# A change to a kernel

A Trainium2 kernel in Tile. Each change is traced through the code before it is run; then its result is given, and at the end why.

## The kernel

This version passes the check below. Parts that the changes do not touch are left out, as marked.

~~~python
from contextlib import ExitStack
import concourse.bass as bass
import concourse.tile as tile
from concourse import mybir
from concourse.masks import make_identity
from concourse._compat import with_exitstack
F32 = mybir.dt.float32
F32R = mybir.dt.float32r
I32 = mybir.dt.int32
F16 = mybir.dt.float16
PSC = 32768.0
BF16 = mybir.dt.bfloat16
AF = mybir.ActivationFunctionType
OP = mybir.AluOpType
AX = mybir.AxisListType
N, D, NT, KT, NP = 384, 1024, 3, 8, 8
E = 6528
EC = E // 128
CELLS = N * N
EPS = 1e-5
@with_exitstack
def gnn_kernel(ctx: ExitStack, tc: tile.TileContext, x, edges, erows, etw, wq, wk, wv, wiq, wik, wiv, wo,
               bcol, bo, out):
    nc = tc.nc
    const = ctx.enter_context(tc.tile_pool(name="const", bufs=1))
    big = ctx.enter_context(tc.tile_pool(name="big", bufs=1))
    wpool = ctx.enter_context(tc.tile_pool(name="wpool", bufs=4))
    work = ctx.enter_context(tc.tile_pool(name="work", bufs=2))
    psum = ctx.enter_context(tc.tile_pool(name="psum", bufs=2, space=bass.MemoryType.PSUM))
    dram = ctx.enter_context(tc.tile_pool(name="dram", bufs=1, space=bass.MemoryType.DRAM))
    ctx.enter_context(tc.manual_schedule())
    EB = 6
    WARM = (20, 6, 0)
    NTAB, RNG = 3, EC // 3
    JI = [0, 1, 3, 5, 8, 11, 14, RNG]
    DETECTS = (0, 3, 6, 2, 2, 2, 4, 4, 4, 2, 2, 2, 2, 2, 2, 2)
    ACT, DVE, POOL, SP = nc.scalar, nc.vector, nc.gpsimd, nc.sync
    def bank(tag):
        return psum.tile([128, 512], F32, tag=tag, name=tag, bufs={"g": 3, "a": 1, "s": 4}[tag])
    def home(tag, dtype=F32, n=KT * N):
        return big.tile([128, n], dtype, tag=tag, name=tag)
    chunks = [(n, m) for n in ("v", "q", "k") for m in range(8)]
    chunks += [("iv", j) for j in range(8)]
    for p in range(8):
        chunks += [("iq", p), ("ik", p)]
    chunks += [("o", k) for k in range(8)]
    NCH = len(chunks)
    W = {"v": wv, "q": wq, "k": wk, "iq": wiq, "ik": wik, "iv": wiv, "o": wo}
    units = [[0], [1], [2], [3], [4, 5], [6, 7]] + [[c, c + 1] for c in range(8, 32, 2)]
    unit_of = {c: i for i, u in enumerate(units) for c in u}
    WO = NCH - 8
    raw, whl = {}, {}
    def load(w):
        if w < NCH:
            n, m = chunks[w]
            raw[w] = wpool.tile([128, D], F32, tag="raw", name="raw", bufs=8)
            SP.dma_start(raw[w], W[n][m])
    cols = const.tile([128, 200], F32, name="cols")
    ncol = [0]
    def col(n=1):
        c = ncol[0]
        ncol[0] += n
        return cols[:, c:c + n]
    l1 = const.tile([128, 56], F32, name="l1")
    l1h = l1.bitcast(BF16).rearrange("p (c two) -> p c two", two=2)[:, :, 1]
    t_u, u_u, e_u, pw = col(18), col(18), col(18), col(4)
    u_g = {n: col() for n in ("iq", "ik", "o")}
    t_g = {n: col() for n in ("iq", "ik", "o")}
    def wscale(w):
        n = chunks[w][0]
        if n in u_g:
            return u_g[n]
        return u_u[:, unit_of[w]:unit_of[w] + 1]
    def planes_of(w):
        t = wpool.tile([128, 2, D], F16, tag="whl", name="whl", bufs=8)
        whl[w] = t[:, 0, :], t[:, 1, :]
    def hi(w, eng=None, c=slice(0, D)):
        if w < NCH:
            if w not in whl:
                planes_of(w)
            if eng is None:
                ACT.activation(whl[w][0][:, c], raw[w][:, c], AF.Copy, scale=wscale(w))
            else:
                eng.tensor_scalar(whl[w][0][:, c], raw[w][:, c], wscale(w), None, op0=OP.mult)
    def lo(w, eng=None, c=slice(0, D)):
        if w < NCH:
            (eng or DVE).scalar_tensor_tensor(whl[w][1][:, c], raw[w][:, c], wscale(w), whl[w][0][:, c],
                                              op0=OP.mult, op1=OP.subtract)
    def own_sum(c):
        planes_of(c)
        ACT.activation(whl[c][1].bitcast(BF16), raw[c], AF.Abs, accum_out=l1[:, c:c + 1])
    def pow2(dst, src, floor):
        DVE.tensor_scalar(dst.bitcast(I32), src.bitcast(I32), 0x7F800000, None, op0=OP.bitwise_and)
        DVE.tensor_scalar(dst, dst, floor, 2.0 ** -14, op0=OP.max, op1=OP.mult)
    def bound_mm(i):
        ps = bank("a" if i < 2 else "s")
        for j, c in enumerate(units[i]):
            nc.tensor.matmul(ps[:, 0:1], ones.to_broadcast([128, 128]), l1h[:, c:c + 1],
                             start=(j == 0), stop=(j == len(units[i]) - 1))
        return ps
    def bound_scale(i, ps):
        t, u, e = (a[:, i:i + 1] for a in (t_u, u_u, e_u))
        pow2(t, ps[:, 0:1], 1.0e-30)
        DVE.reciprocal(u, t)
        DVE.tensor_scalar(e, t, 2.0 ** -10, None, op0=OP.mult)
    scans = [(n, m) for n in ("iq", "ik", "o") for m in range(8)]
    sbuf = {}
    def scan_load(i):
        if 0 <= i < 24:
            n, m = scans[i]
            sbuf[i] = wpool.tile([128, D], F32, tag="scan", name="scan", bufs=3)
            SP.dma_start(sbuf[i], W[n][m])
    def scan_sum(i):
        if 0 <= i < 24:
            t = sbuf.pop(i)
            ACT.activation(t, t, AF.Abs, accum_out=l1[:, 32 + i:33 + i])
    xall = home("F", n=NT * D)
    xt = [xall[:, t * D:(t + 1) * D] for t in range(NT)]
    xna = home("D", n=NT * D)
    xn = [xna[:, t * D:(t + 1) * D] for t in range(NT)]
    ert = work.tile([128, N], F32, tag="e", name="er", bufs=EB)
    er = ert[:, :2 * EC].bitcast(I32)
    bc = const.tile([128, 48], F32, name="bc")
    ew = const.tile([128, 4], F32, name="ew")
    ed = const.tile([128, 3 * EC], I32, name="ed")
    SP.dma_start(ew, etw.partition_broadcast(128))
    for t in range(NT):
        if t == 2:
            load(0)
        SP.dma_start(xt[t], x[t * 128:(t + 1) * 128, :])
    SP.dma_start(er, erows)
    load(1)
    SP.dma_start(ed, edges)
    SP.dma_start(bc, bcol)
    for c in range(2, 7):
        load(c)
    ident = const.tile([128, 128], F32, name="ident")
    make_identity(nc, ident)
    upper = const.tile([128, 128], F32, name="upper")
    epsc, sq, dump, onec = (col() for _ in range(4))
    w8 = col(12)
    ones = onec.bitcast(BF16)[:, 0:1]
    EPSC = 2.0 ** -22
    DVE.memset(epsc, EPS * EPSC)
    ACT.activation(sq, epsc, AF.Exp)
    edge = const.tile([128, 4, EC], F32, name="edge")
# ... lines 147 to 149 left out
    tabs = [dram.tile([CELLS + 128, 1], F32, name=f"tab{g}") for g in range(NTAB)]
    ma = const.tile([128, NT, N], F32, name="ma")
    krow = dram.tile([EC, 128], F32, name="krow")
    zero = work.tile([128, N], F32, tag="e", name="zero", bufs=EB)
# ... lines 154 to 157 left out
        POOL.affine_select(upper, upper, pattern=[[1, 128]], compare_op=OP.is_gt, fill=0.0, base=0,
                           channel_multiplier=-1)
        POOL.iota(dump.bitcast(I32), pattern=[[0, 1]], base=CELLS, channel_multiplier=1)
        POOL.tensor_copy(w8[:, 8:9], dump.bitcast(I32))
        POOL.memset(zero, 0.0)
    def mask_fill():
        POOL.memset(ma, -3.0e38)
        for j in range(NT):
            POOL.tensor_scalar(ma[:, j, j * 128:(j + 1) * 128], ident, 3.0e38, -3.0e38, op0=OP.mult, op1=OP.add)
    def table_clear(g):
        SP.dma_start(tabs[g][:CELLS, :].rearrange("(j p m) o -> p j (m o)", p=128, m=N),
                     zero[:, None, :].to_broadcast([128, NT, N]))
    def mask_keys():
        POOL.tensor_copy(ed.bitcast(F32), ed)
        POOL.tensor_scalar(tmpe[:, 0, :], tmpe[:, 0, :], float(N), None, op0=OP.mult)
        POOL.tensor_tensor(key, tmpe[:, 0, :], tmpe[:, 1, :], OP.add)
    def softplus_a():
        DVE.tensor_scalar(w8[:, 0:4], ew, 0.0, None, op0=OP.max)
        DVE.scalar_tensor_tensor(w8[:, 4:8], ew, -1.0, ew, op0=OP.mult, op1=OP.min)
    def softplus_b():
        ACT.activation(w8[:, 4:8], w8[:, 4:8], AF.Exp)
        ACT.activation(w8[:, 4:8], w8[:, 4:8], AF.Ln, bias=1.0)
        ACT.activation(sq, epsc, AF.Sqrt)
    def softplus_c():
        DVE.tensor_tensor(w8[:, 4:8], w8[:, 4:8], w8[:, 0:4], OP.add)
        DVE.tensor_scalar(w8[:, 4:8], w8[:, 4:8], 8.0, 1.0e-37, op0=OP.mult, op1=OP.max)
# ... lines 184 to 189 left out
    krt = work.tile([128, N], F32, tag="e", name="kr", bufs=EB)
    kf = ert[:, :2 * EC]
    def key_rows():
        POOL.tensor_copy(kf, er)
        POOL.tensor_scalar(kf[:, :EC], kf[:, :EC], float(N), None, op0=OP.mult)
        POOL.tensor_tensor(krt[:, :EC], kf[:, :EC], kf[:, EC:], OP.add)
        SP.dma_start(krow.rearrange("c j -> (c j)").rearrange("(p e) -> p e", p=128), krt[:, :EC])
    rows = {}
    PA = 6
    sc_order = [r * RNG + j for j in range(RNG) for r in range(NTAB)]
    def parts(g):
        return [(r * RNG + g * PA, min(r * RNG + (g + 1) * PA, (r + 1) * RNG)) for r in range(NTAB)]
    krv = {}
    def key_load(g, s):
        if s == 0:
            krv[g] = work.tile([128, 2 * NT * N], F32, tag="pt", name="rows")
        c0, c1 = parts(g)[s]
# ... lines 207 to 210 left out
    def mask_base():
        for j in range(NT):
            d = work.tile([128, N], F32, tag="e", name="d", bufs=EB)
# ... lines 214 to 216 left out
    def mask_detect(c):
        jk = work.tile([128, 128], BF16, tag="junk", name="junk", bufs=2)
        DVE.scalar_tensor_tensor(jk, rows[c], key[:, c:c + 1], upper,
                                 op0=OP.is_equal, op1=OP.mult, accum_out=cnt[:, c:c + 1])
    def mask_index(j0, j1):
        k, n, i, t0 = (a.rearrange("p (r j) -> p r j", r=NTAB)[:, :, j0:j1] for a in (key, cnt, idx, tmpe[:, 0, :]))
        DVE.scalar_tensor_tensor(t0, n, 2.0 * CELLS, k, op0=OP.mult, op1=OP.add)
        DVE.tensor_scalar(i, t0, w8[:, 8:9], None, op0=OP.min)
# ... lines 225 to 238 left out
    def mask_load(g):
        assert nsc[0] == EC
        if g % 2 == 0:
            mbt["t"] = work.tile([128, 2, NT, N], F32, tag="pt", name="mbs")
        mbt[g] = mbt["t"][:, g % 2, :, :]
        POOL.dma_start(mbt[g], tabs[g][:CELLS, :].rearrange("(j p m) o -> p j (m o)", p=128, m=N))
    def mask_select(g):
        DVE.copy_predicated(ma, mbt[g].bitcast(I32), mbt[g])
    hT = home("A", F16, 2 * KT * N).rearrange("p (a k n) -> p a k n", a=2, k=KT)
    lnt = work.tile([128, N], F32, tag="e", name="lnt", bufs=EB)
    lps = {}
    def lcol(t, i, n=1):
        return lnt[:, 24 * t + i:24 * t + i + n]
    def ln_bn(t, h):
        DVE.bn_stats(lnt[:, 80 + 12 * t + 6 * h:86 + 12 * t + 6 * h], xt[t][:, h * 512:(h + 1) * 512])
    def ln_aggr(t):
        DVE.bn_aggr(lcol(t, 0, 2), lnt[:, 80 + 12 * t:92 + 12 * t].rearrange("p (a b) -> p a b", a=2))
        ACT.activation(lcol(t, 2), lcol(t, 1), AF.Sqrt, bias=epsc, scale=EPSC)
        POOL.tensor_scalar(lcol(t, 3), lcol(t, 1), EPSC, EPS * EPSC, op0=OP.mult, op1=OP.add)
    def ln_rstd(t):
        root, vq, inv, rstd = (lcol(t, i) for i in (2, 3, 4, 5))
        DVE.reciprocal(inv, root)
        DVE.scalar_tensor_tensor(root, vq, inv, root, op0=OP.mult, op1=OP.add)
        DVE.reciprocal(rstd, root)
        DVE.tensor_scalar(lcol(t, 6), lcol(t, 0), rstd, -1.0, op0=OP.mult, op1=OP.mult)
    def ln_norm(t, c0, c1, eng):
        src, dst = xt[t][:, c0:c1], xn[t][:, c0:c1]
        if eng is ACT:
            ACT.activation(dst, src, AF.Identity, bias=lcol(t, 6), scale=lcol(t, 5))
        else:
            eng.tensor_scalar(dst, src, lcol(t, 0), lcol(t, 5), op0=OP.subtract, op1=OP.mult)
    def ln_sub(t, c0, c1):
        POOL.tensor_tensor(xn[t][:, c0:c1], xt[t][:, c0:c1], lcol(t, 0).to_broadcast([128, c1 - c0]), OP.subtract)
    def ln_mul(t, c0, c1):
        POOL.tensor_tensor(xn[t][:, c0:c1], xn[t][:, c0:c1], lcol(t, 5).to_broadcast([128, c1 - c0]), OP.mult)
    def ln_turn(t, half):
        ps = lps[t, half] = bank("s" if t < 2 else "g")
# ... lines 276 to 278 left out
    def hblk(t, half, s):
        return hT[:, s, half * 4:half * 4 + 4, t * 128:(t + 1) * 128]
    def ln_hi(t, half, eng=ACT):
        ps = lps[t, half].rearrange("p (k n) -> p k n", k=4)
        if eng is ACT:
            ACT.activation(hblk(t, half, 0), ps, AF.Relu)
        else:
            eng.tensor_scalar(hblk(t, half, 0), ps, 0.0, None, op0=OP.max)
    def ln_lo(t, half):
        DVE.scalar_tensor_tensor(hblk(t, half, 1), lps[t, half].rearrange("p (k n) -> p k n", k=4), 0.0,
                                 hblk(t, half, 0), op0=OP.max, op1=OP.subtract)
    def warm(n):
        for i in range(n):
            ps = bank("g")
            nc.tensor.transpose(ps[:, :128], ident, ident)
# ... lines 294 to 327 left out
    lo(0, c=slice(0, 512))
# ... lines 329 to 331 left out
    lo(0, c=slice(512, D))
# ... lines 333 to 336 left out
    mask_keys()
    def mm3(ps, lhi, llo, rhi, rlo, first, last):
        nc.tensor.matmul(ps, lhi, rhi, start=first, stop=False)
        nc.tensor.matmul(ps, lhi, rlo, start=False, stop=False)
        nc.tensor.matmul(ps, llo, rhi, start=False, stop=last)
    def colmm(ps, w, src, k):
        h, l = whl[w]
        mm3(ps[:, :N], h[:, k * 128:(k + 1) * 128], l[:, k * 128:(k + 1) * 128],
            src[:, 0, k, :], src[:, 1, k, :], k == 0, k == KT - 1)
    def first_group(ps):
        def part(a, b, n0, n1):
            for k in range(KT):
                nc.tensor.matmul(ps[:, n0:n1], whl[0][a][:, k * 128:(k + 1) * 128], hT[:, b, k, n0:n1],
                                 start=(a == b == k == 0), stop=(a == 0 and b == 1 and k == KT - 1))
# ... lines 351 to 355 left out
        for t in range(2):
            for h in range(2):
                ln_lo(t, h)
        part(1, 0, 0, 256)
        own_sum(1)
        slot_pe(0, 2)
        part(0, 1, 0, 256)
        part(0, 0, 256, N)
        hi(1)
        lo(1)
        for h in range(2):
            ln_lo(2, h)
        part(1, 0, 256, N)
        slot_pe(0, 5)
        part(0, 1, 256, N)
    vkF = home("B").rearrange("p (k n) -> p k n", k=KT)
    vT = home("C", F16, 2 * KT * N).rearrange("p (a k n) -> p a k n", a=2, k=KT)
    qT = home("E", F16, 2 * KT * N).rearrange("p (a k n) -> p a k n", a=2, k=KT)
    fl = {"v": vkF, "k": vkF}
    pl = {"v": vT, "q": qT}
    BI = {"q": 0, "k": 1, "v": 2, "iq": 3, "ik": 4, "iv": 5}
    amax = {n: col(8) for n in "vqk"}
    top = {n: col() for n in "vqk"}
    t_x, u_x, B_x, a_x = ({n: col() for n in "vqk"} for _ in range(4))
    bsum = col(3)
    smx8 = col(8)
    ba = {"q": col(8), "k": col(8)}
    t_A, u_A, t_out, nscale, cc, smx = (col() for _ in range(6))
    sA, bA = col(8), col(8)
    def bias(n):
        return bc[:, BI[n] * 8:BI[n] * 8 + 8]
    def evict(n, m, w, ps):
        ACT.activation(fl[n][:, m, :], ps[:, :N], AF.Identity, bias=bias(n)[:, m:m + 1],
                       scale=e_u[:, unit_of[w]:unit_of[w] + 1])
    def absmax(n, m):
        (DVE if (n, m) in AMX else POOL).tensor_reduce(amax[n][:, m:m + 1], fl[n][:, m, :], axis=AX.X, op=OP.max, apply_absolute_value=True)
    AMX = {(n, m) for n in "vqk" for m in range(8)}
    def x_top(n):
        DVE.tensor_reduce(top[n], amax[n], axis=AX.X, op=OP.max)
    def x_turn(n):
        ps = bank("s")
        nc.tensor.transpose(ps[:, :128], top[n].to_broadcast([128, 128]), ident)
        return ps
    def x_scale(n, ps):
        DVE.tensor_reduce(top[n], ps[:, :128], axis=AX.X, op=OP.max)
        pow2(t_x[n], top[n], 1.0e-3)
        DVE.reciprocal(u_x[n], t_x[n])
    def x_hi(n, k):
        DVE.tensor_scalar(pl[n][:, 0, k, :], fl[n][:, k, :], u_x[n], None, op0=OP.mult)
    def x_lo(n, k):
        DVE.scalar_tensor_tensor(pl[n][:, 1, k, :], fl[n][:, k, :], u_x[n], pl[n][:, 0, k, :],
                                 op0=OP.mult, op1=OP.subtract)
    def bias_sums():
        for i, n in enumerate(("iq", "ik", "iv")):
            ACT.activation(smx8, bias(n), AF.Abs, accum_out=bsum[:, i:i + 1])
    def bias_mm():
        ps = bank("s")
        nc.tensor.matmul(ps[:, 0:3], ones.to_broadcast([128, 128]),
                         bsum.bitcast(BF16).rearrange("p (c two) -> p c two", two=2)[:, :, 1], start=True, stop=True)
        DVE.tensor_copy(bsum, ps[:, 0:3])
    def g_mm(n):
        i = 32 + 8 * ("iq", "ik", "o").index(n)
        ps = bank("s")
        nc.tensor.matmul(ps[:, 0:8], ones.to_broadcast([128, 128]), l1h[:, i:i + 8], start=True, stop=True)
        return ps
    def g_scale(n, ps):
        DVE.tensor_reduce(smx, ps[:, 0:8], axis=AX.X, op=OP.max)
        if n != "o":
            i = "qk".index(n[1])
            DVE.tensor_scalar(B_x[n[1]], u_x[n[1]], 2.0 ** -15, None, op0=OP.mult)
            DVE.scalar_tensor_tensor(smx, bsum[:, i:i + 1], B_x[n[1]], smx, op0=OP.mult, op1=OP.add)
        pow2(t_g[n], smx, 1.0e-30 if n == "o" else 1.0e-3)
        DVE.reciprocal(u_g[n], t_g[n])
        if n != "o":
            DVE.scalar_tensor_tensor(a_x[n[1]], u_x[n[1]], 2.0 ** -15, u_g[n], op0=OP.mult, op1=OP.mult)
            DVE.tensor_scalar(ba[n[1]], bias(n), a_x[n[1]], None, op0=OP.mult)
    def common_scale():
        DVE.tensor_tensor(cc, a_x["q"], a_x["k"], OP.mult)
        DVE.reciprocal(nscale, cc)
        DVE.tensor_scalar(nscale, nscale, -0.125, None, op0=OP.mult)
    def mask_scale(j):
        DVE.tensor_scalar(ma[:, j, :], ma[:, j, :], cc, -3.0e38, op0=OP.mult, op1=OP.max)
    U0 = unit_of[24]
    bob = {}
    def ao_scale():
        DVE.tensor_reduce(smx, t_u[:, U0:U0 + 4], axis=AX.X, op=OP.max)
        DVE.tensor_scalar(smx, smx, t_x["v"], 2.0 ** 30, op0=OP.mult, op1=OP.mult)
        DVE.tensor_tensor(smx, smx, bsum[:, 2:3], OP.add)
        pow2(t_A, smx, 1.0e-30)
        DVE.reciprocal(u_A, t_A)
        DVE.tensor_scalar(pw[:, 0:1], u_A, t_x["v"], None, op0=OP.mult)
        for i in range(2):
            DVE.tensor_scalar(sA[:, i:8:2], t_u[:, U0:U0 + 4], pw[:, 0:1], None, op0=OP.mult)
        DVE.tensor_scalar(bA, bias("iv"), u_A, None, op0=OP.mult)
    def out_scale():
        DVE.tensor_tensor(t_out, t_A, t_g["o"], OP.mult)
    own_at = {0: [2], 1: [3, 4], 2: [5, 6], 3: [7, 8], 4: [9]}
    hi_at = {1: [2], 2: [3], 3: [4, 5], 4: [6], 5: [7]}
    bnd_at = {(0, 2): 1, (0, 5): 2, (1, 5): 3, (2, 5): 4, (3, 5): 5, (5, 5): 6}
    for c in range(10, 32):
        own_at[c - 5] = [c]
    for c in range(8, 34):
        hi_at[c - 2] = [c]
    for i in range(7, len(units)):
        bnd_at[units[i][0] - 3, 5] = i
    SCAN0 = 8
    pend, post = [], []
    def flush(q):
        while q:
            q.pop(0)()
    def slot_head(w):
        flush(pend)
        for c in hi_at.get(w, []):
            hi(c)
        for c in own_at.get(w, []):
            own_sum(c)
        scan_sum(w - SCAN0)
        for c in hi_at.get(w, []):
            lo(c)
        flush(post)
        load(w + 7)
        scan_load(w - SCAN0 + 3)
    def slot_mid(w, k):
        if (w, k) in bnd_at:
            bound_scale(bnd_at[w, k], bound_mm(bnd_at[w, k]))
    X_AT = {9: "v", 17: "q", 25: "k"}
    PL_AT = {}
    for i in range(8):
        PL_AT.setdefault(11 + i, []).append(("v", i))
        for n, s in (("q", 19), ("k", 27)):
            PL_AT.setdefault(s + (0, 1, 2, 2, 3, 3, 4, 4)[i], []).append((n, i))
    def slot_extra(w):
        if w in X_AT:
            x_top(X_AT[w])
        for n, k in PL_AT.get(w, []):
            x_hi(n, k)
            x_lo(n, k)
        if w == 0:
            mask_values()
        if w == 12:
            ACT.activation(sq, epsc, AF.Exp)
        if w < NTAB:
            table_clear(w)
        if 3 <= w < 6:
            key_load(1, w - 3)
        if 9 <= w < 12:
            key_load(2, w - 9)
        if w == 13:
            mask_fill()
        if w == 16:
            mask_base()
        if w == 6:
            bias_sums()
        if w < 24:
            detects(DETECTS[w] if w < 16 else 2)
        if w >= 3:
            scatters(2)
        if w >= 29:
            mask_load(w - 29)
        if w == 29:
            bob["b"] = wpool.tile([128, D], F32, tag="scan", name="scan", bufs=3)
            SP.dma_start(bob["b"], bo.partition_broadcast(128))
        if w >= 31:
            for t in range(NT):
                POOL.tensor_tensor(xt[t], xt[t], bob["b"], OP.add)
    def slot_pe(w, k):
        slot_mid(w, k)
        if w == 7 and k == 3:
            bias_mm()
        if k == 1 and w - 1 in X_AT:
            x_scale(X_AT[w - 1], x_turn(X_AT[w - 1]))
        if k == 5 and w == 18:
            ps = g_mm("iq")
            post.append(lambda: g_scale("iq", ps))
        if k == 5 and w == 26:
            ps = g_mm("ik")
            post.append(lambda: g_scale("ik", ps))
            post.append(common_scale)
        if k == 5 and w == 28:
            post.append(ao_scale)
    w = 0
    for n in ("v", "q", "k"):
        if n == "q":
            fl["q"] = home("D").rearrange("p (k n) -> p k n", k=KT)
        for m in range(8):
            slot_head(w)
            slot_extra(w)
            ps = bank("g")
            if w == 0:
                first_group(ps)
            else:
                for k in range(KT):
                    colmm(ps, w, hT, k)
                    slot_pe(w, k)
            pend.append(lambda n=n, m=m, w=w, ps=ps: (evict(n, m, w, ps), absmax(n, m)))
            w += 1
    pl["k"] = home("A", F16, 2 * KT * N).rearrange("p (a k n) -> p a k n", a=2, k=KT)
    vhl = home("D", F16, NT * 2 * NP * 2 * 64).rearrange("p (t h s d) -> p t h s d", t=NT, h=2 * NP, s=2)
    def v2_evict(u, t, ps):
        a = ps[:, :256].rearrange("p (a b) -> p a b", a=4)
        h, l = (vhl[:, t, 4 * u:4 * u + 4, s, :] for s in range(2))
        ACT.activation(h, a, AF.Copy, scale=2.0 ** -15)
        DVE.scalar_tensor_tensor(l, a, 2.0 ** -15, h, op0=OP.mult, op1=OP.subtract)
    for u in range(4):
        for t in range(NT):
            ps = bank("g")
            for k in range(KT):
                if (t, k) in ((0, 0), (1, 4)):
                    slot_head(w + t)
                    slot_extra(w + t)
                h, l = (a[:, k % 4 * 256:k % 4 * 256 + 256] for a in whl[w + k // 4])
                mm3(ps[:, :256], vT[:, 0, k, t * 128:(t + 1) * 128], vT[:, 1, k, t * 128:(t + 1) * 128], h, l,
                    k == 0, k == KT - 1)
                if t != 1:
                    slot_pe(w + t // 2, k)
            pend.append(lambda u=u, t=t, ps=ps: v2_evict(u, t, ps))
            if t == 1:
                flush(pend)
        w += 2
    kT = pl["k"]
    aoT = home("B", F16, 2 * KT * N).rearrange("p (a k n) -> p a k n", a=2, k=KT)
    qk2 = {}
    gps = {}
    tasks, early = [], pend
    now = [-1]
    W0 = w
    def qk_evict(w):
        n, p = chunks[w]
        g = n[1]
        f = work.tile([128, N], F32, tag="f", name="f", bufs=2)
        ACT.activation(f, gps.pop(w)[:, :N], AF.Identity, bias=ba[g][:, p:p + 1], scale=2.0 ** -15)
        t = qk2[g, p] = work.tile([128, 2, N], F16, tag=g + "2", name=g + "2", bufs=3)
        DVE.tensor_copy(t[:, 0, :], f)
        DVE.tensor_tensor(t[:, 1, :], f, t[:, 0, :], OP.subtract)
    LOPOOL = ()
    def qk_head(w):
        hi(w + 2)
        lo(w + 2, POOL if w + 2 in LOPOOL else None)
        load(w + 7)
    def fill_qk():
        nonlocal w
        for p in range(8):
            for n in ("iq", "ik"):
                tasks.append(lambda w=w: qk_head(w))
                if now[0] < 0:
                    flush(early)
                    flush(tasks)
                gps[w] = bank("g")
                for k in range(KT):
                    colmm(gps[w], w, qT if n == "iq" else kT, k)
                    if now[0] < 0:
                        more(w, k)
                    yield 3
                early.append(lambda w=w: qk_evict(w))
                w += 1
    def more(w, k):
        if k == 1 and w - W0 < 3:
            mask_select(w - W0)
        if k == 4 and w - W0 == 2:
            for j in range(NT):
                mask_scale(j)
        if k == 5 and w == W0 + 2:
            ps = g_mm("o")
            early.append(lambda: g_scale("o", ps))
            early.append(out_scale)
    OT = [(0, 0), (0, 1), (1, 0), (1, 1), (2, 0), (2, 1)]
    oacc = {}
    def omm(a, k, c=(0, 512)):
        t, h = OT[a]
        hh, ll = (z[:, h * 512 + c[0]:h * 512 + c[1]] for z in whl[WO + k])
        mm3(oacc[a][:, c[0]:c[1]], aoT[:, 0, k, t * 128:(t + 1) * 128], aoT[:, 1, k, t * 128:(t + 1) * 128],
            hh, ll, k == 0, k == KT - 1)
    def o_step(k):
        return 3 * k + 9
    def wo_head(k):
        hi(WO + k)
        lo(WO + k)
        load(WO + k + 5)
    def fill_o():
        for k in range(2, 8):
            tasks.append(lambda k=k: wo_head(k))
        for k in range(7):
            for a in range(3):
                while now[0] < o_step(k):
                    yield 0
                if k == 0:
                    oacc[a] = bank("g")
                omm(a, k)
                yield 4
    J = 24
    ma_t = [ma[:, t, :] for t in range(NT)]
    sps, es, sts, pls, avs, aof = {}, {}, {}, {}, {}, {}
    ptv = []
    def pt_setup():
        for _ in range(2):
            f = work.tile([128, 2 * NT * N], F32, tag="pt", name="pt").bitcast(F16)
            ptv.extend(f[:, j * 6 * N:(j + 1) * 6 * N].rearrange("p (c n) -> p c n", c=6) for j in range(2))
    def do_S(j):
        p, t = divmod(j, 3)
        q, k = qk2["q", p], qk2["k", p]
        sps[j] = [bank("s"), bank("s")]
        for i, (a, b) in enumerate(((0, 0), (0, 1), (1, 0))):
            for o in range(2):
                r = slice(o * 64, o * 64 + 64)
                nc.tensor.matmul(sps[j][o][:, :N], q[r, a, t * 128:(t + 1) * 128], k[r, b, :],
                                 start=(i == 0), stop=(i == 2))
    def do_ttr(j, o):
        if o == 0:
            sts[j] = work.tile([128, 8], F32, tag="st", name="st", bufs=5)
            es[j] = [work.tile([128, N], F32, tag="e", name="e", bufs=EB) for _ in range(2)]
        DVE.tensor_tensor_reduce(es[j][o], sps[j][o][:, :N], ma_t[j % 3], nscale, 3.0e38, OP.add, OP.min,
                                 sts[j][:, o:o + 1])
    def do_exp(j, o):
        s = sts[j]
        ACT.activation(es[j][o], es[j][o], AF.Exp, bias=s[:, o:o + 1], scale=-1.0, accum_out=s[:, 2 + o:3 + o])
    def do_norm(j):
        DVE.reciprocal(sts[j][:, 4:6], sts[j][:, 2:4])
        DVE.tensor_scalar(sts[j][:, 4:6], sts[j][:, 4:6], PSC, None, op0=OP.mult)
    def do_hi(j, o):
        if o == 0:
            pls[j] = [work.tile([128, 2, N], F16, tag="pp", name="pp", bufs=6) for _ in range(2)]
        ACT.activation(pls[j][o][:, 0, :], es[j][o], AF.Copy, scale=sts[j][:, 4 + o:5 + o])
    def do_lo(j, o):
        DVE.scalar_tensor_tensor(pls[j][o][:, 1, :], es[j][o], sts[j][:, 4 + o:5 + o], pls[j][o][:, 0, :],
                                 op0=OP.mult, op1=OP.subtract)
    def do_turn(j, o):
        p, t = divmod(j, 3)
        SP.dma_start_transpose(ptv[(2 * p + o) % 4][:, :, t * 128:(t + 1) * 128],
                               pls[j][o].rearrange("p a n -> p (a n)"))
    TERMS = ((0, 0), (1, 0), (0, 1))
    def do_av(p):
        ps = avs[p] = bank("a")
        for k in range(3):
            for j, (sv, sp) in enumerate(TERMS):
                for o in range(2):
                    h = 2 * p + o
                    nc.tensor.matmul(ps[o * 64:o * 64 + 64, :N], vhl[:, k, h, sv, :], ptv[h % 4][:, 3 * sp + k, :],
                                     start=(k == 0 and j == 0), stop=(k == 2 and j == 2))
    def do_ao(p):
        f = aof[p] = work.tile([128, N], F32, tag="aof", name="aof")
        ACT.activation(f, avs.pop(p)[:, :N], AF.Identity, scale=sA[:, p:p + 1], bias=bA[:, p:p + 1])
        ACT.activation(aoT[:, 0, p, :], f, AF.Copy)
        (DVE if p == 7 else POOL).tensor_tensor(aoT[:, 1, p, :], f, aoT[:, 0, p, :], OP.subtract)
    gens = [fill_qk(), fill_o()]
    credit = [0.0]
    def fill(n):
        credit[0] += n
        while credit[0] > 0 and gens:
            try:
                c = next(gens[0])
            except StopIteration:
                gens.pop(0)
                continue
            if c == 0:
                credit[0] = 0.0
                return
            credit[0] -= c
    PRE, RATE = 84, 16
    fill(PRE)
    pt_setup()
    AVLAG = 6
    for j in range(J + 4):
        now[0] = j
        if j < J:
            do_S(j)
        fill(RATE / 2)
        fill(RATE / 2)
        if 0 <= j - AVLAG and (j - AVLAG) % 3 == 0 and (j - AVLAG) // 3 < 8:
            do_av((j - AVLAG) // 3)
        flush(early)
        if 0 <= j - 1 < J:
            for o in range(2):
                do_hi(j - 1, o)
        if j < J:
            do_ttr(j, 0)
            do_ttr(j, 1)
        if 0 <= j - 1 < J:
            for o in range(2):
                do_lo(j - 1, o)
        if j < J:
            do_exp(j, 0)
            do_exp(j, 1)
            do_norm(j)
        if 0 <= j - AVLAG and (j - AVLAG) % 3 == 0 and (j - AVLAG) // 3 < 8:
            do_ao((j - AVLAG) // 3)
        if 0 <= j - 1 < J:
            for o in range(2):
                do_turn(j - 1, o)
        flush(tasks)
    while gens:
        now[0] = 999
        fill(999)
    def finish(a, c=(0, 512)):
        t, h = OT[a]
        y = xall[:, t * D + h * 512 + c[0]:t * D + h * 512 + c[1]]
        DVE.scalar_tensor_tensor(y, oacc[a][:, c[0]:c[1]], t_out, y, op0=OP.mult, op1=OP.add)
        SP.dma_start(out[t * 128:(t + 1) * 128, h * 512 + c[0]:h * 512 + c[1]], y)
    for a in range(3, 6):
        oacc[a] = bank("s")
        for k in range(7):
            omm(a, k)
    for a in range(6):
        omm(a, 7)
        finish(a)
def kernel(x, src, dst, edge_type_5, L0_gnn_edge_type_weights, L0_gnn_wq, L0_gnn_bq, L0_gnn_wk, L0_gnn_bk,
           L0_gnn_wv, L0_gnn_bv, L0_gnn_wiq, L0_gnn_biq, L0_gnn_wik, L0_gnn_bik, L0_gnn_wiv, L0_gnn_biv,
           L0_gnn_wo, L0_gnn_bo):
    import numpy as np
    import concourse.bacc as bacc
    from concourse.bass_utils import run_bass_kernel_spmd
    def rows(w):
        return np.ascontiguousarray(np.asarray(w).reshape(8, 128, 8, 128).transpose(0, 3, 2, 1)).reshape(8, 128, 1024)
    def cols(w):
        return np.ascontiguousarray(np.asarray(w).T).reshape(8, 128, 1024)
    def units(w):
        t = np.ascontiguousarray(np.asarray(w).T).reshape(2, 4, 128, 4, 256)
        return np.ascontiguousarray(t.transpose(3, 0, 2, 1, 4)).reshape(8, 128, 1024)
    ins = {
        "x": np.asarray(x),
        "edges": np.ascontiguousarray(np.concatenate(
            [np.asarray(a).reshape(EC, 128).T for a in (src, dst, edge_type_5)], axis=1)),
        "erows": np.ascontiguousarray(np.concatenate([np.asarray(a).reshape(128, EC) for a in (src, dst)], axis=1)),
        "etw": np.asarray(L0_gnn_edge_type_weights),
        "wq": rows(L0_gnn_wq), "wk": rows(L0_gnn_wk), "wv": rows(L0_gnn_wv),
        "wiq": rows(L0_gnn_wiq), "wik": rows(L0_gnn_wik),
        "wiv": units(L0_gnn_wiv), "wo": cols(L0_gnn_wo),
        "bcol": np.ascontiguousarray(np.concatenate(
            [np.asarray(b).reshape(8, 128).T for b in (L0_gnn_bq, L0_gnn_bk, L0_gnn_bv, L0_gnn_biq, L0_gnn_bik, L0_gnn_biv)],
            axis=1)),
        "bo": np.asarray(L0_gnn_bo),
    }
    nc = bacc.Bacc("TRN2", target_bir_lowering=False, num_devices=1)
    arrays, args = {}, []
    for name, a in ins.items():
        arrays[f"in_{name}_dram"] = a
        args.append(nc.dram_tensor(f"in_{name}_dram", a.shape, mybir.dt.from_np(a.dtype), kind="ExternalInput").ap())
    args.append(nc.dram_tensor("out_0_dram", (N, D), F32, kind="ExternalOutput").ap())
    with tile.TileContext(nc) as tc:
        gnn_kernel(tc, *args)
    r = run_bass_kernel_spmd(nc, [arrays], core_ids=[0])
    return r.results[0]["out_0_dram"]
~~~

## The check

Each version is built for the chip and then run in the instruction-level simulator with its race detector on. The run must end, and the outputs must be finite and agree with the reference within bounds. A version can fail by a data race, a semaphore race, a deadlock, NaN or inf, wrong values, a read of memory that it has not written, or a refusal by the build. The simulator fills memory that was never written with NaN and refuses most reads of bytes that still belong to an earlier tile. Tile gives a tile its slot at its first write; tiles of one tag take their slots in the order in which the code first writes them, while other ready work may be reordered; a deadlock over slots is found when the kernel is built.

## Change 1, to the kernel above

~~~diff
--- before.py
+++ after.py
@@ -46,7 +46,7 @@
     chunks += [("o", k) for k in range(8)]
     NCH = len(chunks)
     W = {"v": wv, "q": wq, "k": wk, "iq": wiq, "ik": wik, "iv": wiv, "o": wo}
-    units = [[0], [1], [2], [3], [4, 5], [6, 7]] + [[c, c + 1] for c in range(8, 32, 2)]
+    units = [[0], [1], [2], [3], [4, 5], [6, 7]] + [[c, c + 1] for c in (8, 10, 12, 14, 24, 26, 28, 30)]
     unit_of = {c: i for i, u in enumerate(units) for c in u}
     WO = NCH - 8
     raw, whl = {}, {}
@@ -61,11 +61,11 @@
         c = ncol[0]
         ncol[0] += n
         return cols[:, c:c + n]
-    l1 = const.tile([128, 56], F32, name="l1")
+    l1 = const.tile([128, 64], F32, name="l1")
     l1h = l1.bitcast(BF16).rearrange("p (c two) -> p c two", two=2)[:, :, 1]
     t_u, u_u, e_u, pw = col(18), col(18), col(18), col(4)
-    u_g = {n: col() for n in ("iq", "ik", "o")}
-    t_g = {n: col() for n in ("iq", "ik", "o")}
+    u_g = {n: col() for n in ("k", "iq", "ik", "o")}
+    t_g = {n: col() for n in ("k", "iq", "ik", "o")}
     def wscale(w):
         n = chunks[w][0]
         if n in u_g:
@@ -89,6 +89,7 @@
     def own_sum(c):
         planes_of(c)
         ACT.activation(whl[c][1].bitcast(BF16), raw[c], AF.Abs, accum_out=l1[:, c:c + 1])
+    SMALL = 2.0 ** -100
     def pow2(dst, src, floor):
         DVE.tensor_scalar(dst.bitcast(I32), src.bitcast(I32), 0x7F800000, None, op0=OP.bitwise_and)
         DVE.tensor_scalar(dst, dst, floor, 2.0 ** -14, op0=OP.max, op1=OP.mult)
@@ -100,18 +101,18 @@
         return ps
     def bound_scale(i, ps):
         t, u, e = (a[:, i:i + 1] for a in (t_u, u_u, e_u))
-        pow2(t, ps[:, 0:1], 1.0e-30)
+        pow2(t, ps[:, 0:1], SMALL)
         DVE.reciprocal(u, t)
         DVE.tensor_scalar(e, t, 2.0 ** -10, None, op0=OP.mult)
-    scans = [(n, m) for n in ("iq", "ik", "o") for m in range(8)]
+    scans = [(n, m) for n in ("k", "iq", "ik", "o") for m in range(8)]
     sbuf = {}
     def scan_load(i):
-        if 0 <= i < 24:
+        if 0 <= i < 32:
             n, m = scans[i]
             sbuf[i] = wpool.tile([128, D], F32, tag="scan", name="scan", bufs=3)
             SP.dma_start(sbuf[i], W[n][m])
     def scan_sum(i):
-        if 0 <= i < 24:
+        if 0 <= i < 32:
             t = sbuf.pop(i)
             ACT.activation(t, t, AF.Abs, accum_out=l1[:, 32 + i:33 + i])
     xall = home("F", n=NT * D)
@@ -123,7 +124,7 @@
     bc = const.tile([128, 48], F32, name="bc")
     ew = const.tile([128, 4], F32, name="ew")
     ed = const.tile([128, 3 * EC], I32, name="ed")
-    SP.dma_start(ew, etw.partition_broadcast(128))
+    ACT.dma_start(ew, etw.partition_broadcast(128))
     for t in range(NT):
         if t == 2:
             load(0)
@@ -361,35 +362,48 @@
         slot_pe(0, 2)
         part(0, 1, 0, 256)
         part(0, 0, 256, N)
+        for h in range(2):
+            ln_lo(2, h)
         hi(1)
         lo(1)
-        for h in range(2):
-            ln_lo(2, h)
         part(1, 0, 256, N)
         slot_pe(0, 5)
         part(0, 1, 256, N)
-    vkF = home("B").rearrange("p (k n) -> p k n", k=KT)
+    vk = home("B")
+    vF = vk.rearrange("p (k n) -> p k n", k=KT)
+    kT = vk.bitcast(F16).rearrange("p (a k n) -> p a k n", a=2, k=KT)
     vT = home("C", F16, 2 * KT * N).rearrange("p (a k n) -> p a k n", a=2, k=KT)
     qT = home("E", F16, 2 * KT * N).rearrange("p (a k n) -> p a k n", a=2, k=KT)
-    fl = {"v": vkF, "k": vkF}
+    fl = {"v": vF}
     pl = {"v": vT, "q": qT}
     BI = {"q": 0, "k": 1, "v": 2, "iq": 3, "ik": 4, "iv": 5}
     amax = {n: col(8) for n in "vqk"}
     top = {n: col() for n in "vqk"}
-    t_x, u_x, B_x, a_x = ({n: col() for n in "vqk"} for _ in range(4))
-    bsum = col(3)
+    t_x, u_x = ({n: col() for n in "vqk"} for _ in range(2))
+    B_x, a_x = ({n: col() for n in ("k", "iq", "ik")} for _ in range(2))
+    bsum = col(4)
+    ksc = col()
     smx8 = col(8)
-    ba = {"q": col(8), "k": col(8)}
+    ba = {n: col(8) for n in ("k", "iq", "ik")}
     t_A, u_A, t_out, nscale, cc, smx = (col() for _ in range(6))
     sA, bA = col(8), col(8)
     def bias(n):
         return bc[:, BI[n] * 8:BI[n] * 8 + 8]
     def evict(n, m, w, ps):
-        ACT.activation(fl[n][:, m, :], ps[:, :N], AF.Identity, bias=bias(n)[:, m:m + 1],
-                       scale=e_u[:, unit_of[w]:unit_of[w] + 1])
-    def absmax(n, m):
-        (DVE if (n, m) in AMX else POOL).tensor_reduce(amax[n][:, m:m + 1], fl[n][:, m, :], axis=AX.X, op=OP.max, apply_absolute_value=True)
-    AMX = {(n, m) for n in "vqk" for m in range(8)}
+        if n == "k":
+            f = work.tile([128, N], F32, tag="f", name="f", bufs=2)
+            h, l = (kT[:, s, m, :] for s in range(2))
+            ACT.activation(f, ps[:, :N], AF.Identity, bias=ba[n][:, m:m + 1], scale=2.0 ** -15)
+        else:
+            f = fl[n][:, m, :]
+            ACT.activation(f, ps[:, :N], AF.Identity, bias=bias(n)[:, m:m + 1],
+                           scale=e_u[:, unit_of[w]:unit_of[w] + 1])
+        def rest():
+            if n == "k":
+                DVE.tensor_copy(h, f)
+                POOL.tensor_tensor(l, f, h, OP.subtract)
+            DVE.tensor_reduce(amax[n][:, m:m + 1], f, axis=AX.X, op=OP.max, apply_absolute_value=True)
+        post.append(rest)
     def x_top(n):
         DVE.tensor_reduce(top[n], amax[n], axis=AX.X, op=OP.max)
     def x_turn(n):
@@ -398,39 +412,45 @@
         return ps
     def x_scale(n, ps):
         DVE.tensor_reduce(top[n], ps[:, :128], axis=AX.X, op=OP.max)
-        pow2(t_x[n], top[n], 1.0e-3)
+        if n == "k":
+            DVE.tensor_scalar(top[n], top[n], t_g[n], 32.0, op0=OP.mult, op1=OP.mult)
+        pow2(t_x[n], top[n], 2.0 ** -10)
         DVE.reciprocal(u_x[n], t_x[n])
+        if n != "v":
+            DVE.tensor_scalar(B_x["i" + n], u_x[n], 2.0 ** -15, None, op0=OP.mult)
+        if n == "k":
+            DVE.tensor_scalar(ksc, B_x["ik"], t_g[n], 32.0, op0=OP.mult, op1=OP.mult)
     def x_hi(n, k):
         DVE.tensor_scalar(pl[n][:, 0, k, :], fl[n][:, k, :], u_x[n], None, op0=OP.mult)
     def x_lo(n, k):
         DVE.scalar_tensor_tensor(pl[n][:, 1, k, :], fl[n][:, k, :], u_x[n], pl[n][:, 0, k, :],
                                  op0=OP.mult, op1=OP.subtract)
     def bias_sums():
-        for i, n in enumerate(("iq", "ik", "iv")):
+        for i, n in enumerate(("k", "iq", "ik", "iv")):
             ACT.activation(smx8, bias(n), AF.Abs, accum_out=bsum[:, i:i + 1])
     def bias_mm():
         ps = bank("s")
-        nc.tensor.matmul(ps[:, 0:3], ones.to_broadcast([128, 128]),
+        nc.tensor.matmul(ps[:, 0:4], ones.to_broadcast([128, 128]),
                          bsum.bitcast(BF16).rearrange("p (c two) -> p c two", two=2)[:, :, 1], start=True, stop=True)
-        DVE.tensor_copy(bsum, ps[:, 0:3])
+        DVE.tensor_copy(bsum, ps[:, 0:4])
+        DVE.memset(B_x["k"], 1.0 / 32)
     def g_mm(n):
-        i = 32 + 8 * ("iq", "ik", "o").index(n)
-        ps = bank("s")
+        i = 32 + 8 * ("k", "iq", "ik", "o").index(n)
+        ps = bank("a" if n == "o" else "s")
         nc.tensor.matmul(ps[:, 0:8], ones.to_broadcast([128, 128]), l1h[:, i:i + 8], start=True, stop=True)
         return ps
     def g_scale(n, ps):
         DVE.tensor_reduce(smx, ps[:, 0:8], axis=AX.X, op=OP.max)
         if n != "o":
-            i = "qk".index(n[1])
-            DVE.tensor_scalar(B_x[n[1]], u_x[n[1]], 2.0 ** -15, None, op0=OP.mult)
-            DVE.scalar_tensor_tensor(smx, bsum[:, i:i + 1], B_x[n[1]], smx, op0=OP.mult, op1=OP.add)
-        pow2(t_g[n], smx, 1.0e-30 if n == "o" else 1.0e-3)
+            i = ("k", "iq", "ik").index(n)
+            DVE.scalar_tensor_tensor(smx, bsum[:, i:i + 1], B_x[n], smx, op0=OP.mult, op1=OP.add)
+        pow2(t_g[n], smx, SMALL if n == "o" else 2.0 ** -10)
         DVE.reciprocal(u_g[n], t_g[n])
         if n != "o":
-            DVE.scalar_tensor_tensor(a_x[n[1]], u_x[n[1]], 2.0 ** -15, u_g[n], op0=OP.mult, op1=OP.mult)
-            DVE.tensor_scalar(ba[n[1]], bias(n), a_x[n[1]], None, op0=OP.mult)
+            DVE.tensor_scalar(a_x[n], u_g[n], B_x[n], None, op0=OP.mult)
+            DVE.tensor_scalar(ba[n], bias(n), a_x[n], None, op0=OP.mult)
     def common_scale():
-        DVE.tensor_tensor(cc, a_x["q"], a_x["k"], OP.mult)
+        DVE.tensor_tensor(cc, a_x["iq"], a_x["ik"], OP.mult)
         DVE.reciprocal(nscale, cc)
         DVE.tensor_scalar(nscale, nscale, -0.125, None, op0=OP.mult)
     def mask_scale(j):
@@ -440,8 +460,8 @@
     def ao_scale():
         DVE.tensor_reduce(smx, t_u[:, U0:U0 + 4], axis=AX.X, op=OP.max)
         DVE.tensor_scalar(smx, smx, t_x["v"], 2.0 ** 30, op0=OP.mult, op1=OP.mult)
-        DVE.tensor_tensor(smx, smx, bsum[:, 2:3], OP.add)
-        pow2(t_A, smx, 1.0e-30)
+        DVE.tensor_tensor(smx, smx, bsum[:, 3:4], OP.add)
+        pow2(t_A, smx, SMALL)
         DVE.reciprocal(u_A, t_A)
         DVE.tensor_scalar(pw[:, 0:1], u_A, t_x["v"], None, op0=OP.mult)
         for i in range(2):
@@ -451,14 +471,23 @@
         DVE.tensor_tensor(t_out, t_A, t_g["o"], OP.mult)
     own_at = {0: [2], 1: [3, 4], 2: [5, 6], 3: [7, 8], 4: [9]}
     hi_at = {1: [2], 2: [3], 3: [4, 5], 4: [6], 5: [7]}
-    bnd_at = {(0, 2): 1, (0, 5): 2, (1, 5): 3, (2, 5): 4, (3, 5): 5, (5, 5): 6}
-    for c in range(10, 32):
+    bnd_at = {(0, 2): 1, (0, 5): 2, (1, 5): 3, (2, 5): 4, (3, 5): 5, (5, 2): 6}
+    for c in range(10, 16):
         own_at[c - 5] = [c]
+    for c in range(24, 32):
+        own_at[c - 6] = [c]
     for c in range(8, 34):
         hi_at[c - 2] = [c]
     for i in range(7, len(units)):
-        bnd_at[units[i][0] - 3, 5] = i
-    SCAN0 = 8
+        c = units[i][0]
+        bnd_at[(c - 3, 2) if c < 16 else (c - 4, 5)] = i
+    SCAN0 = 5
+    X_AT = {9: "v", 17: "q", 25: "k"}
+    PL_AT = {}
+    for i in range(8):
+        PL_AT[11 + i] = [("v", i)]
+        PL_AT.setdefault((19, 20, 22, 23, 25, 26, 28, 29)[i], []).append(("q", i))
+    G_AT = {(13, 2): "k", (21, 5): "iq", (29, 5): "ik"}
     pend, post = [], []
     def flush(q):
         while q:
@@ -466,7 +495,7 @@
     def slot_head(w):
         flush(pend)
         for c in hi_at.get(w, []):
-            hi(c)
+            hi(c, DVE if c % 3 == 1 and 3 < c < 34 else None)
         for c in own_at.get(w, []):
             own_sum(c)
         scan_sum(w - SCAN0)
@@ -478,12 +507,6 @@
     def slot_mid(w, k):
         if (w, k) in bnd_at:
             bound_scale(bnd_at[w, k], bound_mm(bnd_at[w, k]))
-    X_AT = {9: "v", 17: "q", 25: "k"}
-    PL_AT = {}
-    for i in range(8):
-        PL_AT.setdefault(11 + i, []).append(("v", i))
-        for n, s in (("q", 19), ("k", 27)):
-            PL_AT.setdefault(s + (0, 1, 2, 2, 3, 3, 4, 4)[i], []).append((n, i))
     def slot_extra(w):
         if w in X_AT:
             x_top(X_AT[w])
@@ -522,15 +545,12 @@
         slot_mid(w, k)
         if w == 7 and k == 3:
             bias_mm()
-        if k == 1 and w - 1 in X_AT:
+        if k == 5 and w - 1 in X_AT:
             x_scale(X_AT[w - 1], x_turn(X_AT[w - 1]))
-        if k == 5 and w == 18:
-            ps = g_mm("iq")
-            post.append(lambda: g_scale("iq", ps))
-        if k == 5 and w == 26:
-            ps = g_mm("ik")
-            post.append(lambda: g_scale("ik", ps))
-            post.append(common_scale)
+        if (w, k) in G_AT:
+            g_scale(G_AT[w, k], g_mm(G_AT[w, k]))
+            if G_AT[w, k] == "ik":
+                common_scale()
         if k == 5 and w == 28:
             post.append(ao_scale)
     w = 0
@@ -547,10 +567,9 @@
                 for k in range(KT):
                     colmm(ps, w, hT, k)
                     slot_pe(w, k)
-            pend.append(lambda n=n, m=m, w=w, ps=ps: (evict(n, m, w, ps), absmax(n, m)))
+            pend.append(lambda n=n, m=m, w=w, ps=ps: evict(n, m, w, ps))
             w += 1
-    pl["k"] = home("A", F16, 2 * KT * N).rearrange("p (a k n) -> p a k n", a=2, k=KT)
-    vhl = home("D", F16, NT * 2 * NP * 2 * 64).rearrange("p (t h s d) -> p t h s d", t=NT, h=2 * NP, s=2)
+    vhl = home("A", F16, NT * 2 * NP * 2 * 64).rearrange("p (t h s d) -> p t h s d", t=NT, h=2 * NP, s=2)
     def v2_evict(u, t, ps):
         a = ps[:, :256].rearrange("p (a b) -> p a b", a=4)
         h, l = (vhl[:, t, 4 * u:4 * u + 4, s, :] for s in range(2))
@@ -572,8 +591,7 @@
             if t == 1:
                 flush(pend)
         w += 2
-    kT = pl["k"]
-    aoT = home("B", F16, 2 * KT * N).rearrange("p (a k n) -> p a k n", a=2, k=KT)
+    aoT = home("D", F16, 2 * KT * N).rearrange("p (a k n) -> p a k n", a=2, k=KT)
     qk2 = {}
     gps = {}
     tasks, early = [], pend
@@ -583,15 +601,21 @@
         n, p = chunks[w]
         g = n[1]
         f = work.tile([128, N], F32, tag="f", name="f", bufs=2)
-        ACT.activation(f, gps.pop(w)[:, :N], AF.Identity, bias=ba[g][:, p:p + 1], scale=2.0 ** -15)
+        ACT.activation(f, gps.pop(w)[:, :N], AF.Identity, bias=ba[n][:, p:p + 1],
+                       scale=2.0 ** -15 if g == "q" else ksc)
         t = qk2[g, p] = work.tile([128, 2, N], F16, tag=g + "2", name=g + "2", bufs=3)
-        DVE.tensor_copy(t[:, 0, :], f)
-        DVE.tensor_tensor(t[:, 1, :], f, t[:, 0, :], OP.subtract)
+        def planes():
+            DVE.tensor_copy(t[:, 0, :], f)
+            DVE.tensor_tensor(t[:, 1, :], f, t[:, 0, :], OP.subtract)
+        later.append(planes)
     LOPOOL = ()
+    later, soon = [], []
     def qk_head(w):
-        hi(w + 2)
-        lo(w + 2, POOL if w + 2 in LOPOOL else None)
-        load(w + 7)
+        scan_sum(w - SCAN0)
+        scan_load(w - SCAN0 + 3)
+        for c in {W0: [w + 2], W0 + 1: [w + 2, w + 3]}.get(w, [w + 3]):
+            hi(c)
+            (soon if now[0] >= 0 else later).append(lambda c=c: (lo(c), load(c + 5)))
     def fill_qk():
         nonlocal w
         for p in range(8):
@@ -600,11 +624,15 @@
                 if now[0] < 0:
                     flush(early)
                     flush(tasks)
+                    flush(later)
                 gps[w] = bank("g")
                 for k in range(KT):
                     colmm(gps[w], w, qT if n == "iq" else kT, k)
                     if now[0] < 0:
                         more(w, k)
+                    if (w, k) == (W0 + 5, 5):
+                        ps = g_mm("o")
+                        early.append(lambda ps=ps: (g_scale("o", ps), out_scale()))
                     yield 3
                 early.append(lambda w=w: qk_evict(w))
                 w += 1
@@ -614,34 +642,33 @@
         if k == 4 and w - W0 == 2:
             for j in range(NT):
                 mask_scale(j)
-        if k == 5 and w == W0 + 2:
-            ps = g_mm("o")
-            early.append(lambda: g_scale("o", ps))
-            early.append(out_scale)
-    OT = [(0, 0), (0, 1), (1, 0), (1, 1), (2, 0), (2, 1)]
+    OT = [(0, 0, 512), (0, 512, D), (1, 0, 512), (1, 512, D), (2, 0, 512), (2, 512, 768), (2, 768, D)]
     oacc = {}
-    def omm(a, k, c=(0, 512)):
-        t, h = OT[a]
-        hh, ll = (z[:, h * 512 + c[0]:h * 512 + c[1]] for z in whl[WO + k])
-        mm3(oacc[a][:, c[0]:c[1]], aoT[:, 0, k, t * 128:(t + 1) * 128], aoT[:, 1, k, t * 128:(t + 1) * 128],
+    def omm(a, k):
+        t, c0, c1 = OT[a]
+        hh, ll = (z[:, c0:c1] for z in whl[WO + k])
+        mm3(oacc[a][:, :c1 - c0], aoT[:, 0, k, t * 128:(t + 1) * 128], aoT[:, 1, k, t * 128:(t + 1) * 128],
             hh, ll, k == 0, k == KT - 1)
+        return 4 if c1 - c0 > 256 else 2
     def o_step(k):
-        return 3 * k + 9
+        return 3 * k + 8
+    wready = [0, 0, 0] + [99] * 5
     def wo_head(k):
         hi(WO + k)
-        lo(WO + k)
-        load(WO + k + 5)
+        soon.append(lambda: (lo(WO + k), load(WO + k + 5)))
+        wready[k] = now[0] + 2
     def fill_o():
-        for k in range(2, 8):
-            tasks.append(lambda k=k: wo_head(k))
-        for k in range(7):
-            for a in range(3):
-                while now[0] < o_step(k):
-                    yield 0
-                if k == 0:
-                    oacc[a] = bank("g")
-                omm(a, k)
-                yield 4
+        todo = [(a, k) for k in range(6) for a in range(3)]
+        todo += [(a, k) for k in range(6) for a in range(3, 7)] + [(a, 6) for a in range(3)]
+        while todo:
+            a, k = todo[0]
+            if now[0] < max(o_step(k), wready[k], J + 1 if a > 2 else 0):
+                yield 0
+                continue
+            todo.pop(0)
+            if k == 0:
+                oacc[a] = bank("g" if a < 3 else "s")
+            yield omm(a, k)
     J = 24
     ma_t = [ma[:, t, :] for t in range(NT)]
     sps, es, sts, pls, avs, aof = {}, {}, {}, {}, {}, {}
@@ -671,13 +698,22 @@
     def do_norm(j):
         DVE.reciprocal(sts[j][:, 4:6], sts[j][:, 2:4])
         DVE.tensor_scalar(sts[j][:, 4:6], sts[j][:, 4:6], PSC, None, op0=OP.mult)
+        for o in PO:
+            POOL.tensor_tensor(es[j][o], es[j][o], sts[j][:, 4 + o:5 + o].to_broadcast([128, N]), OP.mult)
     def do_hi(j, o):
         if o == 0:
             pls[j] = [work.tile([128, 2, N], F16, tag="pp", name="pp", bufs=6) for _ in range(2)]
-        ACT.activation(pls[j][o][:, 0, :], es[j][o], AF.Copy, scale=sts[j][:, 4 + o:5 + o])
+        if o in PO:
+            DVE.tensor_copy(pls[j][o][:, 0, :], es[j][o])
+        else:
+            ACT.activation(pls[j][o][:, 0, :], es[j][o], AF.Copy, scale=sts[j][:, 4 + o:5 + o])
+    PO = (1,)
     def do_lo(j, o):
-        DVE.scalar_tensor_tensor(pls[j][o][:, 1, :], es[j][o], sts[j][:, 4 + o:5 + o], pls[j][o][:, 0, :],
-                                 op0=OP.mult, op1=OP.subtract)
+        if o in PO:
+            POOL.tensor_tensor(pls[j][o][:, 1, :], es[j][o], pls[j][o][:, 0, :], OP.subtract)
+        else:
+            DVE.scalar_tensor_tensor(pls[j][o][:, 1, :], es[j][o], sts[j][:, 4 + o:5 + o], pls[j][o][:, 0, :],
+                                     op0=OP.mult, op1=OP.subtract)
     def do_turn(j, o):
         p, t = divmod(j, 3)
         SP.dma_start_transpose(ptv[(2 * p + o) % 4][:, :, t * 128:(t + 1) * 128],
@@ -714,47 +750,48 @@
     fill(PRE)
     pt_setup()
     AVLAG = 6
-    for j in range(J + 4):
+    WSTEPS = {18: 3, 19: 4, 20: 5, 22: 6, 23: 7}
+    for j in range(J + 8):
         now[0] = j
         if j < J:
             do_S(j)
         fill(RATE / 2)
-        fill(RATE / 2)
         if 0 <= j - AVLAG and (j - AVLAG) % 3 == 0 and (j - AVLAG) // 3 < 8:
             do_av((j - AVLAG) // 3)
+        fill(RATE / 2)
+        if 0 <= j - 1 < J:
+            do_hi(j - 1, 0)
         flush(early)
+        if j < J:
+            for o in range(2):
+                do_ttr(j, o)
+                do_exp(j, o)
         if 0 <= j - 1 < J:
-            for o in range(2):
-                do_hi(j - 1, o)
-        if j < J:
-            do_ttr(j, 0)
-            do_ttr(j, 1)
-        if 0 <= j - 1 < J:
+            do_hi(j - 1, 1)
             for o in range(2):
                 do_lo(j - 1, o)
-        if j < J:
-            do_exp(j, 0)
-            do_exp(j, 1)
-            do_norm(j)
+                do_turn(j - 1, o)
+        flush(later)
         if 0 <= j - AVLAG and (j - AVLAG) % 3 == 0 and (j - AVLAG) // 3 < 8:
             do_ao((j - AVLAG) // 3)
-        if 0 <= j - 1 < J:
-            for o in range(2):
-                do_turn(j - 1, o)
+        if j < J:
+            do_norm(j)
         flush(tasks)
+        if j in WSTEPS:
+            wo_head(WSTEPS[j])
+        later.extend(soon)
+        soon.clear()
     while gens:
         now[0] = 999
         fill(999)
-    def finish(a, c=(0, 512)):
-        t, h = OT[a]
-        y = xall[:, t * D + h * 512 + c[0]:t * D + h * 512 + c[1]]
-        DVE.scalar_tensor_tensor(y, oacc[a][:, c[0]:c[1]], t_out, y, op0=OP.mult, op1=OP.add)
-        SP.dma_start(out[t * 128:(t + 1) * 128, h * 512 + c[0]:h * 512 + c[1]], y)
-    for a in range(3, 6):
-        oacc[a] = bank("s")
-        for k in range(7):
-            omm(a, k)
-    for a in range(6):
+    def finish(a):
+        t, c0, c1 = OT[a]
+        y = xall[:, t * D + c0:t * D + c1]
+        DVE.scalar_tensor_tensor(y, oacc[a][:, :c1 - c0], t_out, y, op0=OP.mult, op1=OP.add)
+        SP.dma_start(out[t * 128:(t + 1) * 128, c0:c1], y)
+    for a in range(7):
+        if a > 2:
+            omm(a, 6)
         omm(a, 7)
         finish(a)
 def kernel(x, src, dst, edge_type_5, L0_gnn_edge_type_weights, L0_gnn_wq, L0_gnn_bq, L0_gnn_wk, L0_gnn_bk,
~~~

### Trace

1. Hunks in order.
- `units`: entries for chunks 16–23 removed.
- `l1` 56→64 columns; `u_g`, `t_g` gain "k".
- `SMALL` replaces the 1.0e-30 floors; `scans` has 32 entries.
- The `ew` load moves to ACT.
- `first_group`: `ln_lo(2, h)` precedes `hi(1)`.
- `kT` becomes an F16 view of home "B"; k eviction uses tag "f"; the split and absmax go to `post`.
- `x_scale`, `bsum`, `g_scale` and `common_scale` are re-indexed; `ksc` is new.
- `bnd_at`, `own_at`, `SCAN0`, `PL_AT` and `G_AT` are rescheduled; some `hi` calls go to DVE.
- `vhl` moves to home "A", `aoT` to "D".
- `qk_head` takes over the late scans; `later` and `soon` queues are added.
- `OT` has seven pieces, four of them in "s" banks.
- The attention loop is reordered, with POOL and DVE handling o=1.

2. Columns: 54+4 for the unit scales, 8 for the g pairs, 4+12 = 82; amax 24 and top 3 = 109; t_x/u_x 6, B_x/a_x 6, bsum 4, ksc 1 = 126; smx8 8, ba 24 = 158; six singles and 16 = 180 of 200. Printed lines fit.

3. Units are now 0..13 and `unit_of[24]` is 10, so `t_u[:, U0:U0 + 4]` is units 10–13. Chunks 16–23 have no unit; does anything look them up? `wscale` returns `u_g[n]` for "k" first, and `evict` takes the "k" branch. No KeyError.

4. Bounds: unit 6 at (5,2) needs `own_sum(8)`, `(9)` at slots 3 and 4. Unit 9 at (11,2) needs 14 and 15, at slots 9 and 10. Unit 10 at (20,5) needs 24 and 25, at 18 and 19; `hi(24)` is at 22. Unit 13 at (26,5) needs 30 and 31, at 24 and 25; `hi(30)` is at 28. `own_sum(24)` reads raw[24], loaded at slot 17. All written first.

5. Scans: `scan_sum(i)` runs at w=i+5. The k group ends at 12 and is read at (13,2), before `hi(16)` at 14. iq ends at 20 and is read at (21,5); ik ends at 28 and is read at (29,5), a t=2 trip. `hi(32)` is at 30 and `hi(33)` at 31. The o group ends in `qk_head(36)`; see step 11.

6. Can `bob` choke tag "scan" (bufs=3)? At slot 29 after `scan_load(27)`, scans 25, 26 and 27 are live, so bob waits for `scan_sum(25)` at slot 30. That ACT sum uses data already loaded and needs nothing behind bob on SP. Then 28 waits for `scan_sum(26)` at 31, and 29 and 30 for 27 in `qk_head(32)` and bob's POOL adds at slot 31, in either order. Every wait points to work independent of it: a stall, no cycle.

7. Tag "whl" (8): first-write order is now 20, 24, 21, 25, 22, 26, 23, 27, 28, 29. At slot 23 `own_sum(29)` has live 23–28 plus itself, seven. At slot 25 `own_sum(31)` has 24–31, exactly eight, after 23 is read. A strict rotation would instead give 29 the slot of 24, whose readers come at slot 24, and ACT would then also hold up chunk 23's eviction. Slots are however drawn from a free pool at first write, so the live count decides. It fits. In the o phase 48–55 are eight, with 47 finished near j=18 and 55 first written at the end of j=23.

8. Does `kT` overwrite v before its split? v block k occupies bytes 1536k to 1536k+1535 and is read at slot 11+k. The k eviction of m runs at slot 17+m, writing 768m and 6144+768m. m=0 touches v blocks 0 and 4, read at 11 and 15; m=2 touches 1 and 5 at slot 19; m=6 touches 3 and 7 at slot 23, block 7 being read at slot 18. One tile, so the overlaps are ordered by tracking, and each write follows its reads.

9. Homes: `hT`, `vhl`, `aoT` and the flat q are 12288 bytes each. `hT` is last read in slot 23; `vhl` is first written after the u=0 products. Flat q is last read at slot 29; `aoT` is first written at j=6. No lifetime overlap.

10. Scale of k: `ln_rstd` forms root+vq/root, which is twice the root, and EPSC is 2^-22, so hT carries 2^10. The sum then carries u_g·2^10; times 2^-15 it is u_g/32, and `ba["k"]` is bias·u_g·(1/32). These agree. With LayerNorm magnitude at most 32, the result is below 2^15, inside F16. `top` is multiplied by t_g·32, restoring true k. In `qk_evict`, ksc = u_x·2^-15·t_g·32 cancels u_g/32 and leaves the factor in `a_x["ik"]`; iq keeps 2^-15. `bsum` order is k, iq, ik, iv and `ao_scale` takes column 3. `B_x["k"]` is set at (7,3), before (13,2). Values agree.

11. Prefill: 84 credits are 28 trips: w=32–34 and k=0–3 of 35. j=0 runs six trips, starting 36, and flushes `qk_head(36)` at its end, giving `scan_sum(31)`. The w=37, k=5 trip comes at j=3; `g_mm("o")` takes the "a" bank, and `early` reads it in the same j. `do_av(0)` takes "a" at j=6. `t_A` dates from slot 29. Closed.

12. q2/k2 planes: the pair for p ends after 16p−12 trips; p=2 at j=3 for `do_S(6)`, p=7 at j=18 for `do_S(21)`. `later` is flushed in the evicting iteration. `qk_head` hi's w+3, and lo follows one j later, while a chunk takes 1.5 j. Loads 39–55 come from c=34–50 without a gap.

13. Attention: `do_norm(j)` on POOL scales es[j][1] after its exp; next j, DVE copies the high plane and POOL subtracts it. The operands are SBUF, so POOL's lack of PSUM access is respected, as the Trainium skill requires. `do_turn(j-1)` follows both planes; `do_av(p)` at j=3p+6 follows turns ending at 3p+3, and reuse of that ptv view starts at 3p+7. All transposes are issued from SP; the Trainium skill's corruption case needs two transposing streams, and ACT's only new DMA is a plain copy.

14. Output: wo 3–7 get hi at j=18, 19, 20, 22, 23 and lo one j later; `wready` admits reads at 20, 21, 22, 24, 25. aoT[k] is written at 3k+6 and read from 3k+8. Pieces 3–6 open four "s" banks only at j≥25, after the scores of j=23 are consumed. Each accumulation owns a bank, at most 512 columns. The last loop runs k=6 for a>2 and k=7 for all, so every start and stop appears once and the columns cover D.

15. Small checks: `hi(c, DVE…)` reads SBUF with a [128,1] scalar, legal. `post` is flushed after `pend` in each `slot_head`, the last k rest at slot 24, before `x_top("k")` at 25. The moved `ln_lo(2)` still precedes `part(0, 1, 256, N)`. Lines of detects, scatters, key_load and others are left out and do not decide anything here.

16. No fault was found. The riskiest new access is the interleaved whl order around `own_sum(29)` and `own_sum(31)`; the live count of at most eight, with slots taken from a free pool, closes it. The `kT` over v overlay is next, closed by the slot numbers of step 8. The forecast is a pass.

Verdict before the run: it passes the check (chance of passing: 82 in 100).

### Result

The version passed the check. It also gave the right result on a Trainium2 chip.

## Why change 1 passed

A near version deadlocked:

~~~text
DeadlockException: Deadlock detected!
Tile B_1169 (needed by I-1234, InstTensorCopy from kernel.py::401) is waiting for a slot of tag 'B' (without tag= or offset=, a tile's tag is its name) of pool 'big' (bufs=1); all of that tag's slots are held by B_267.
Tile scan_1351 (needed by I-1352, InstDMACopy from kernel.py::113) is waiting for a slot of tag 'scan' (without tag= or offset=, a tile's tag is its name) of pool 'wpool' (bufs=3); all of that tag's slots are held by scan_1178, scan_1239, scan_1292.
If the tiles on a line above must be live at the same time, raise bufs= for their tag or give some of them another tag.
  line 828, in kernel: with tile.TileContext(nc) as tc:
~~~

From that version to this one (the hunks that bear on the fault; 5 others are left out):

~~~diff
--- before.py
+++ after.py
@@ -363,15 +363,17 @@
         part(0, 1, 0, 256)
         part(0, 0, 256, N)
+        for h in range(2):
+            ln_lo(2, h)
         hi(1)
         lo(1)
-        for h in range(2):
-            ln_lo(2, h)
         part(1, 0, 256, N)
         slot_pe(0, 5)
         part(0, 1, 256, N)
-    vkF = home("B").rearrange("p (k n) -> p k n", k=KT)
+    vk = home("B")
+    vF = vk.rearrange("p (k n) -> p k n", k=KT)
+    kT = vk.bitcast(F16).rearrange("p (a k n) -> p a k n", a=2, k=KT)
     vT = home("C", F16, 2 * KT * N).rearrange("p (a k n) -> p a k n", a=2, k=KT)
     qT = home("E", F16, 2 * KT * N).rearrange("p (a k n) -> p a k n", a=2, k=KT)
-    fl = {"v": vkF}
+    fl = {"v": vF}
     pl = {"v": vT, "q": qT}
     BI = {"q": 0, "k": 1, "v": 2, "iq": 3, "ik": 4, "iv": 5}
@@ -556,6 +558,4 @@
         if n == "q":
             fl["q"] = home("D").rearrange("p (k n) -> p k n", k=KT)
-        if n == "k":
-            kT = home("B", F16, 2 * KT * N).rearrange("p (a k n) -> p a k n", a=2, k=KT)
         for m in range(8):
             slot_head(w)
~~~

The place most likely to break is home "B", where the k planes overlay flat v. Slot 17 evicts k chunk 0, but `PL_AT[11 + i] = [("v", i)]` still has v blocks to split until i=7 at slot 18, so both uses are live together.

The line that keeps it right is `kT = vk.bitcast(F16).rearrange(...)`: one tile and one slot, with overlaps ordered as accesses to the same tile. In bytes, k chunk m writes 768m and 6144+768m. Each v block it covers is read at an earlier slot.

The near version differs by `kT = home("B", F16, 2 * KT * N)`, a second tile of tag "B" with bufs=1. Its message says B_1169, needed by an InstTensorCopy (likely `DVE.tensor_copy(h, f)` in `rest`), waits for the slot held by B_267, likely flat v. That copy, of k chunk 0, runs in slot 17's `flush(post)`, ahead of `slot_extra(17)` and `slot_extra(18)`, which issue `x_hi` and `x_lo` for v blocks 6 and 7. In-order DVE thus waits for a release that needs later DVE work. The waiting scan_1351 is likely downstream of the stall.

The deciding rule comes from the message: a new tile of a one-slot tag waits until the old tile is released.

The trace in hindsight. Step 8 decided it: "One tile, so the overlaps are ordered by tracking". Its byte ranges and slots recount correctly, but it stopped at overwriting and did not ask what a second "B" tile would do. Step 16 ranked the whl order first and the overlay second; the near run shows the overlay was the sharper edge.

Step 5 is right at "read at (29,5), a t=2 trip": w=28 with t=2 gives 28 + 2 // 2 = 29. Step 9 is inexact at "first written after the u=0 products": `slot_head` at t=1, k=4 already flushes the first `v2_evict`, after only the t=0 products of u=0. Its conclusion stands, since hT is last read in slot 23. 

Step 7 rested on slots being taken by live count; the pass settles that this order builds. It also settles the scan-tag doubt of step 6.

To carry over. When a change lets new data reuse a bufs=1 home while the old data is still being read, check whether it is a view of the same tile or a second tile of that tag, and whether the first write of a second tile precedes the old tile's last read on the same in-order engine.
